# A change to a kernel

A Trainium2 kernel in raw Bass for eight cores. Each change is traced through the code before it is run; then its result is given, and at the end why.

## The inputs

From the reference program:

~~~python
kernel_name = 'mk_adaln_d2_jaxref_r8_97a993'
~~~

The reference program's inputs, by name, type and shape, before any split over the cores:

~~~text
L0_attn_seq: float32 [2, 1024, 128]
L0_attn_g_norm: float32 [128]
L0_attn_W_qkv: float32 [128, 3072]
L0_attn_W_out: float32 [1024, 128]
L0_attn_pm: float32 [2, 16, 16, 64]
L0_ffn_gate_w: float32 [64, 128]
L0_ffn_gate_bias: float32 [64]
L0_ffn_Wg: float32 [64, 88, 128]
L0_ffn_Wu: float32 [64, 88, 128]
L0_ffn_Wd: float32 [64, 128, 88]
L0_ffn_Sg: float32 [176, 128]
L0_ffn_Su: float32 [176, 128]
L0_ffn_Sd: float32 [128, 176]
L0_c: float32 [2, 128]
L0_wmod: float32 [128, 768]
L1_attn_norm_w: float32 [128]
L1_attn_op_w: float32 [128, 128]
L1_attn_op_b: float32 [128]
L1_attn_f_in_w: float32 [514, 64]
L1_attn_f_conv_w: float32 [384, 4]
L1_attn_f_conv_b: float32 [384]
L1_attn_f_dt_bias: float32 [2]
L1_attn_f_A_log: float32 [2]
L1_attn_f_D: float32 [2]
L1_attn_f_gnorm_w: float32 [128]
L1_attn_f_outp_w: float32 [64, 128]
L1_attn_b_in_w: float32 [514, 64]
L1_attn_b_conv_w: float32 [384, 4]
L1_attn_b_conv_b: float32 [384]
L1_attn_b_dt_bias: float32 [2]
L1_attn_b_A_log: float32 [2]
L1_attn_b_D: float32 [2]
L1_attn_b_gnorm_w: float32 [128]
L1_attn_b_outp_w: float32 [64, 128]
L1_ffn_w_router: float32 [128, 16]
L1_ffn_b_router: float32 [16]
L1_ffn_w1: float32 [512, 128]
L1_ffn_b1: float32 [512]
L1_ffn_w2: float32 [128, 512]
L1_ffn_b2: float32 [128]
L1_c: float32 [2, 128]
L1_wmod: float32 [128, 768]
~~~

## The kernel

This version passes the check below. Parts that the changes do not touch are left out, as marked.

~~~python
from contextlib import ExitStack
import numpy as np
import concourse.bass as bass
from concourse import mybir
F32 = mybir.dt.float32
F32R = mybir.dt.float32r
BF16 = mybir.dt.bfloat16
ALU = mybir.AluOpType
ACT = mybir.ActivationFunctionType
AX = mybir.AxisListType
P = 128
CORES, SPLIT_BATCH = 8, 2
BATCH, SEQ = 1, 1024
QUARTERS = CORES // SPLIT_BATCH
OWN = SEQ // QUARTERS
TOK = BATCH * SEQ
TILES = TOK // P
BLK = 256
# ... lines 19 to 23 left out
KEYS = SEG + PM
# ... lines 25 to 27 left out
QG = 4
UNITS = (ITER // P) * HEADS // QG
EXPERTS, FF, GROUPS, TOPG = 64, 88, 8, 4
GSIZE = EXPERTS // GROUPS
CHUNKS = EXPERTS * FF // P + 2
HD = 64
CONVPAD = 6
BLOCKS16, FBLK, FTOP = 16, 32, 4
# ... lines 36 to 40 left out
    def sb(name, shape, dt=F32):
        return ctx.enter_context(nc.sbuf_tensor(prefix + name, shape, dt))
# ... lines 43 to 47 left out
    def sem(name):
        return ctx.enter_context(nc.semaphore(prefix + name))
    return sb, ps, sem
def stage_start(nc, d, g):
    with ExitStack() as ctx:
        _, _, sem = alloc(nc, ctx)
        s_x, s_pad = sem("g_x"), sem("g_pad")
# ... lines 55 to 76 left out
        sb, ps, sem = alloc(nc, ctx)
# ... lines 78 to 237 left out
    a.maskb, a.identb = sb("maskb", [P, QG * KEYS], BF16), sb("identb", [P, P], BF16)
# ... lines 239 to 248 left out
def stage_attention(nc, d, g, a):
    with ExitStack() as ctx:
        sb, ps, sem = alloc(nc, ctx)
# ... lines 252 to 255 left out
        S = sb("S", [P, 2, 2, ITER])
# ... lines 257 to 261 left out
        PR = sb("PR", [P, 4, QG, KEYS])
        PT = sb("PT", [KEYS, 4, QG, P])
# ... lines 264 to 272 left out
        s_sc, s_mx, s_nm, s_exp, s_sum, s_rc, s_pr = (sem("a_" + n) for n in ("sc", "mx", "nm", "exp", "sum", "rc", "pr"))
        s_tr, s_ptev, s_av, s_oev, s_y, s_yev = (sem("a_" + n) for n in ("tr", "ptev", "av", "oev", "y", "yev"))
# ... lines 275 to 285 left out
        wo, pmk, maskb, identb, V = a.wo, a.pmk, a.maskb, a.identb, a.V
# ... lines 287 to 301 left out
        def _(pe):
            def scores(it, par, u):
# ... lines 304 to 307 left out
                bank = s_bank[:, u % 2, 0:QG * KEYS]
# ... lines 309 to 557 left out
RING, AHEAD, TBS = 4, 2, 2
# ... lines 559 to 564 left out
def stage_route(nc, d, g, r, e):
    with ExitStack() as ctx:
        sb, ps, sem = alloc(nc, ctx)
        gate, gbias = r.gate, r.gbias
        shape = [P, TILES, EXPERTS]
        HALF = TILES // 2
# ... lines 571 to 574 left out
        T8 = sb("T8", [P, TILES, 8])
        GM = sb("GM", [P, TILES, GROUPS])
        WS, WR = sb("WS", [P, TILES]), sb("WR", [P, TILES])
        RH = sb("RH", [P, TILES, EXPERTS], F32R)
        SP = sb("SP", [P, TILES, 2, EXPERTS])
        lg = ps.banks("lg", 2, HALF * EXPERTS).rearrange("p h (t e) -> p h t e", t=HALF)
        rt = ps("rt", [P, 2, 4, P])
        s_lg, s_sig, s_v, s_tr, s_ev, s_hl = (sem("r_" + n) for n in ("lg", "sig", "v", "tr", "ev", "hl"))
# ... lines 583 to 701 left out
def stage_experts(nc, d, g, e):
# ... lines 703 to 706 left out
    with ExitStack() as ctx:
        sb, ps, sem = alloc(nc, ctx)
        W, WH, WL = e.W, e.WH, e.WL
# ... lines 710 to 792 left out
        def _(act):
# ... lines 794 to 799 left out
            def high(U, j):
# ... lines 801 to 803 left out
                nc.scalar.activation(HHh[:, j, :], HH[:, j, :], ACT.Copy).then_inc(s_hi, 1)
            def take_sums(half):
                act.wait_ge(s_down, (half + 1) * CHUNKS * TBS)
                for tb in range(TBS):
                    nc.scalar.activation(g.Y[:, cols(half, tb)], acc[:, tb, :], ACT.Copy).then_inc(s_out, 1)
# ... lines 809 to 854 left out
        sb, _, _ = alloc(nc, ctx)
        g.RT = sb("RT", [P, TOK], F32R)
        g.Hh, g.Hl = sb("Hh", [P, TOK], F32R), sb("Hl", [P, TOK], F32R)
        _, ps, sem = alloc(nc, ctx)
# ... lines 859 to 869 left out
def mamba_loads(d, g, sb, sem):
# ... lines 871 to 880 left out
    for b in range(BATCH):
        t0, blocks = b * SEQ, (b + 1) * SEQ // BLK
# ... lines 883 to 889 left out
def stage_mamba_project(nc, g, m):
    with ExitStack() as ctx:
        sb, ps, sem = alloc(nc, ctx)
# ... lines 893 to 904 left out
        s_pad, s_wc, s_dt, s_v, s_act, s_job, s_ev, s_sum = (
            sem("p_" + n) for n in ("pad", "wc", "dt", "v", "act", "job", "ev", "sum"))
# ... lines 907 to 910 left out
        def blocks(eng, body):
# ... lines 912 to 954 left out
        def _(act):
            act.sem_inc(s_ev, 4)
            act.wait_ge(s_wc, 1)
            nc.scalar.activation(wch[:, :, :, :], wc[:, :, :, :], ACT.Copy).then_inc(s_wch, 1)
            act.wait_ge(s_pad, 5)
            for b in range(BATCH):
                act.wait_ge(m.s_u2[b], 64)
                for dr in range(DIRS):
                    nc.scalar.activation(U2h[:, dr, b, :], U2[:, dr, b, :], ACT.Copy).then_inc(s_u2h, 1)
# ... lines 964 to 1021 left out
def stage_mamba_scan(nc, g, m):
    SEQS, STEPS, SLOTS = DIRS * BATCH, SEQ // P, 4
    with ExitStack() as ctx:
        sb, ps, sem = alloc(nc, ctx)
# ... lines 1026 to 1038 left out
        (s_z, s_cp, s_ar, s_t, s_d, s_ed, s_bt, s_gm, s_dx, s_ds, s_mt, s_y, s_y1, s_y2, s_h1, s_h2, s_yt, s_yev) = (
            sem("s_" + n) for n in ("z", "cp", "ar", "t", "d", "ed", "bt", "gm", "dx", "ds", "mt", "y", "y1", "y2", "h1",
# ... lines 1041 to 1044 left out
        def tile(i, q):
            dr, b = q // BATCH, q % BATCH
            return i + b * STEPS if dr == 0 else i * -1 + (b * STEPS + STEPS - 1)
# ... lines 1048 to 1065 left out
        def _(act):
            nc.scalar.preload_act_table(ACT.Exp)
            def copy(i, q, U):
                if not early(U, SLOTS):
                    act.wait_ge(s_y, U - (SLOTS - 1))
                nc.scalar.activation(CP[:, U % SLOTS, :, :], m.XBC[:, q // BATCH, :, at(i, q)], ACT.Copy).then_inc(s_cp, 1)
            def body(i, q, U):
# ... lines 1073 to 1079 left out
                if not early(U, SLOTS):
                    act.wait_ge(s_mt, U - (SLOTS - 1))
                    act.wait_ge(s_y, U - (SLOTS - 1))
                nc.scalar.activation(ED[:, U % SLOTS, :, :], d_ps[:, q % 2, 0:2, :], ACT.Exp).then_inc(s_ed, 1)
                nc.scalar.activation(BT[:, U % SLOTS, :], d_ps[:, q % 2, 2, :], ACT.Copy).then_inc(s_bt, 1)
            def take_y(i, q, U):
                act.wait_ge(s_yt, U + 1)
                nc.scalar.activation(m.YB[:, q // BATCH, at(i, q)], yt_ps[:, q % 2, 0, :], ACT.Copy).then_inc(s_yev, 1)
# ... lines 1088 to 1093 left out
        def _(pool):
# ... lines 1095 to 1102 left out
            def body(i, q, U):
# ... lines 1104 to 1108 left out
                if not early(U):
                    pool.wait_ge(s_y, U - 1)
# ... lines 1111 to 1113 left out
        def _(pe):
# ... lines 1115 to 1128 left out
            def phase2(i, q, U):
                k = q % 2
                pe.wait_ge(s_mt, U + 1)
# ... lines 1132 to 1140 left out
                nc.tensor.matmul(y_ps[:, k, 2, :], BT[:, U % SLOTS, :], DS[:, k, :, :], start=True, stop=True).then_inc(s_y, 1)
# ... lines 1142 to 1161 left out
        def _(dve):
            nc.vector.memset(HST[:, :, :, :], 0.0).then_inc(s_z, 1)
            def body(i, q, U):
# ... lines 1165 to 1167 left out
                if not early(U):
                    dve.wait_ge(s_y, U - 1)
# ... lines 1170 to 1175 left out
                nc.vector.tensor_tensor(MT[:, k, :, :], ED[:, U % SLOTS, :, :], GM[:, k, :].unsqueeze(1).broadcast_to([P, 2, P]),
                                        ALU.mult).then_inc(s_mt, 1)
                if not early(U, 1):
                    result(*back(i, q, 1), U - 1)
            def result(i, q, U):
                k = q % 2
                dve.wait_ge(s_y, U + 1)
# ... lines 1183 to 1194 left out
def stage_mamba_output(nc, g, m):
    with ExitStack() as ctx:
        sb, ps, sem = alloc(nc, ctx)
# ... lines 1198 to 1253 left out
        def _(act):
# ... lines 1255 to 1263 left out
            def take_cat(n):
                blk = n // 2
                if n % 2:
# ... lines 1267 to 1269 left out
                    nc.scalar.activation(CAT[:, blk % 2, :], cat_ps[:, blk % 2, :], ACT.Copy).then_inc(s_cc, 1)
            steps((square, 0), (root, 1), (take_cat, 3))
        @block.gpsimd
        def _(pool):
# ... lines 1274 to 1277 left out
            def diagonal(n):
# ... lines 1279 to 1281 left out
                nc.gpsimd.tensor_tensor(DL[:, n % 2, :, :], g.ident[:, :].unsqueeze(1).broadcast_to([P, TB, P]),
                                        RL[:, n, :].unsqueeze(2).broadcast_to([P, TB, P]), ALU.mult).then_inc(s_dl, 1)
            steps((gate, 0), (diagonal, 2))
        @block.vector
        def _(dve):
# ... lines 1287 to 1290 left out
            def inverse(n):
# ... lines 1292 to 1299 left out
                nc.vector.tensor_tensor(DH[:, n % 2, :, :], g.ident[:, :].unsqueeze(1).broadcast_to([P, TB, P]),
                                        RH[:, n, :].unsqueeze(2).broadcast_to([P, TB, P]), ALU.mult).then_inc(s_r, 1)
# ... lines 1302 to 1316 left out
        sb, _, _ = alloc(nc, ctx)
# ... lines 1318 to 1327 left out
    f.wr, f.br = sb("wr", [P, BLOCKS16]), sb("br", [P, BLOCKS16])
    f.w1, f.b1, f.w2 = sb("w1", [P, HID1]), sb("b1", [P, HID1 // P]), sb("w2", [P, HID1 // P, P])
    f.w1h, f.w1l = (sb(n, [P, HID1], F32R) for n in ("w1h", "w1l"))
    f.sel, f.identb = sb("fsel", [BLOCKS16, HID1], BF16), sb("fidentb", [P, P], BF16)
    return f, [(f.wr[:, :], d["wr"]), (f.br[:, :], d["br"]), (f.w1[:, :], d["w1T"]), (f.b1[:, :], d["b1"]),
               (f.w2[:, :, :], d["w2T"]), (f.sel[:, :], d["self"]), (f.identb[:, :], d["identb"])]
def stage_ffn(nc, g, f, out):
    CH = HID1 // P
    with ExitStack() as ctx:
        sb, ps, sem = alloc(nc, ctx)
        wr, br, b1, w2, sel, identb = f.wr, f.br, f.b1, f.w2, f.sel, f.identb
        Hh, Hl = sb("fHh", [P, TOK], F32R), sb("fHl", [P, TOK], F32R)
        shape = [P, TILES, BLOCKS16]
        V, MX, SM, RC = sb("fV", shape), sb("fMX", [P, TILES]), sb("fSM", [P, TILES]), sb("fRC", [P, TILES])
        PA, PR = sb("PA", [P, TILES, BLOCKS16 + FTOP]), sb("fPR", [P, TILES, BLOCKS16 + FTOP])
        T8, MK = sb("fT8", [P, TILES, 8]), sb("MK", shape, BF16)
        MKT = sb("MKT", [BLOCKS16, TOK], BF16)
        HR = sb("HR", [P, CH, TOK])
        lg = ps("flg", [P, 512])
        mt_ps = ps("mt_ps", [BLOCKS16, 8, P], BF16)
        h_ps, y_ps = ps.banks("fh", 4, BLK), ps.banks("fy", 2, BLK)
        s_lg, s_v, s_exp, s_mt, s_mev, s_h, s_hr, s_mb, s_hm, s_y, s_yb, s_x, s_out = (
            sem("f_" + n) for n in ("lg", "v", "exp", "mt", "mev", "h", "hr", "mb", "hm", "y", "yb", "x", "out"))
# ... lines 1351 to 1355 left out
        def _(sp):
            sp.wait_ge(s_x, BLKS + QUARTERS)
# ... lines 1358 to 1360 left out
        def _(pe):
# ... lines 1362 to 1364 left out
            mm.then_inc(s_lg, 1)
            for J in range(JOBS):
                if J >= 4:
                    pe.wait_ge(s_hr, BLKS + J - 3)
                pe.wait_ge(s_v, J // CH + 1)
# ... lines 1370 to 1374 left out
            for half in range(BATCH):
                if half:
                    pe.wait_ge(s_mev, 1)
                for t in range(8):
                    mm = nc.tensor.transpose(mt_ps[:, t, :], MK[:, 8 * half + t, :], identb[:, :])
                mm.then_inc(s_mt, 1)
            for J in range(JOBS + 1):
                if J < JOBS:
                    pe.wait_ge(s_mev, J // (JOBS // BATCH) + 1)
                    if J == 0:
                        pe.wait_ge(s_hr, BLKS + JOBS)
                    if J >= 2:
                        pe.wait_ge(s_hm, J - 1)
                    nc.tensor.matmul(h_ps[:, 2 + J % 2, :], sel[:, (J % CH) * P:(J % CH + 1) * P], MKT[:, cols(J // CH)],
                                     start=True, stop=True).then_inc(s_mb, 1)
                if J >= 1:
                    K = J - 1
                    b, c = K // CH, K % CH
                    pe.wait_ge(s_hm, K + 1)
# ... lines 1394 to 1396 left out
                    if c == CH - 1:
                        mm.then_inc(s_y, 1)
        @block.scalar
        def _(act):
            nc.scalar.preload_act_table(ACT.Exp)
            for b in range(BLKS):
                nc.scalar.activation(Hh[:, cols(b)], g.H[:, cols(b)], ACT.Copy).then_inc(s_hr, 1)
            for J in range(JOBS):
                if J == 4:
                    act.wait_ge(s_v, BLKS + 3)
                    nc.scalar.activation(V[:, :, :], V[:, :, :], ACT.Exp).then_inc(s_exp, 1)
                act.wait_ge(s_h, J + 1)
                nc.scalar.activation(HR[:, J % CH, cols(J // CH)], h_ps[:, J % 4, :], ACT.Relu,
                                     bias=b1[:, J % CH:J % CH + 1]).then_inc(s_hr, 1)
            for half in range(BATCH):
                act.wait_ge(s_mt, half + 1)
                nc.scalar.activation(MKT[:, half * SEQ:(half + 1) * SEQ].rearrange("e (t k) -> e t k", t=8),
                                     mt_ps[:, :, :], ACT.Copy).then_inc(s_mev, 1)
            for b in range(BLKS):
                act.wait_ge(s_y, b + 1)
                nc.scalar.activation(g.Y[:, cols(b)], y_ps[:, b % 2, :], ACT.Identity, bias=g.vec["b2"]).then_inc(s_yb, 1)
        @block.vector
        def _(dve):
# ... lines 1420 to 1426 left out
            for b in range(BLKS):
                dve.wait_ge(s_hr, b + 1)
                step(nc.vector.tensor_tensor(Hl[:, cols(b)], g.H[:, cols(b)], Hh[:, cols(b)], ALU.subtract), wait=False)
            over = lambda t: t[:, :].unsqueeze(2).broadcast_to(shape)
            dve.wait_ge(s_lg, 1)
# ... lines 1432 to 1438 left out
            dve.wait_ge(s_exp, 1)
# ... lines 1440 to 1442 left out
            for t in range(TILES):
                step(nc.vector.max(T8[:, t, :], PA[:, t, :]), wait=(t == TILES - 1))
            for t in range(TILES):
                step(nc.vector.match_replace(PR[:, t, :], T8[:, t, :], PA[:, t, :], -1.0), wait=(t == TILES - 1))
            step(nc.vector.tensor_scalar(MK[:, :, :], PR[:, :, 0:BLOCKS16], -1.0, None, ALU.is_equal))
            assert n == FFN_STEPS, n
            for J in range(JOBS):
                at = HR[:, J % CH, cols(J // CH)]
                dve.wait_ge(s_mb, J + 1)
                dve.wait_ge(s_hr, BLKS + J + 1)
                nc.vector.tensor_tensor(at, at, h_ps[:, 2 + J % 2, :], ALU.mult).then_inc(s_hm, 1)
            for b in range(BLKS):
                batch = b * BLK // SEQ
                dve.wait_ge(s_yb, b + 1)
                nc.vector.scalar_tensor_tensor(out=g.X[:, cols(b)], in0=g.Y[:, cols(b)],
                                               scalar=g.mod[:, 1, 5, batch:batch + 1], in1=g.X[:, cols(b)],
                                               op0=ALU.mult, op1=ALU.add).then_inc(s_x, 1)
            for q in range(QUARTERS):
                dve.wait_ge(s_x, BLKS + q)
                quarter = g.X[:, q * OWN:(q + 1) * OWN]
                if q == 0:
                    nc.vector.tensor_scalar(g.H[:, 0:OWN], quarter, g.mine[:, 0:1], None, ALU.mult).then_inc(s_x, 1)
                else:
                    nc.vector.scalar_tensor_tensor(out=g.H[:, 0:OWN], in0=quarter, scalar=g.mine[:, q:q + 1],
                                                   in1=g.H[:, 0:OWN], op0=ALU.mult, op1=ALU.add).then_inc(s_x, 1)
# ... lines 1468 to 1471 left out
        sb, _, _ = alloc(nc, ctx)
# ... lines 1473 to 1496 left out
WIN = OWN + 2 * HALO
WT = 88
WTILES = WIN // WT
# ... lines 1500 to 1511 left out
def window_start(d, g, nc, w, a):
    n = SPAN
    sb, sem = a.sb, a.sem
# ... lines 1515 to 1520 left out
    s_x, s_c, s_id, s_vec, s_silu, s_first, s_dve, s_one = (
# ... lines 1522 to 1524 left out
    def sync_program(sp):
        sp.dma_start(a.X0[:, :], d["x_span"]).then_inc(s_x, 16)
        sp.dma_start(g.center[:, :], d["center"]).then_inc(s_x, 16)
# ... lines 1528 to 1534 left out
        sp.dma_start(a.identb[:, :], d["identb"]).then_inc(a.s_mask, 16)
# ... lines 1536 to 1564 left out
    def tensor_program(pe):
# ... lines 1566 to 1579 left out
        pe.wait_ge(s_x, 32)
        nc.tensor.matmul(d_ps, g.center[:, :], a.X0[:, :], start=True, stop=True).then_inc(s_d, 1)
# ... lines 1582 to 1624 left out
    a.sb, a.sem = sb, sem
# ... lines 1626 to 1629 left out
    a.mask, a.identb = sb("amask", [P, 2 * KEYS + HALO_KEYS + PM], BF16), sb("identb", [P, P], BF16)
# ... lines 1631 to 1641 left out
def window_attention(nc, g, w, a, e, prefetch):
    STEPS, QUARTER, HALO_STEP, RING = 9, 4, 7, 3
# ... lines 1644 to 1651 left out
    HK = HALO_KEYS + PM
    with ExitStack() as ctx:
        sb, _, sem = alloc(nc, ctx, "own_")
        TURNS = 4
        T, S = sb("T", [P, TURNS, SPAN]), sb("S", [P, TURNS, SPAN])
# ... lines 1657 to 1660 left out
        PR, PT = sb("PR", [P, RING, QG * KEYS]), sb("PT", [HK, RING, QG, P])
# ... lines 1662 to 1665 left out
        s_sc, s_mn, s_exp, s_sum, s_rc, s_pr = (sem("a_" + n) for n in ("sc", "mn", "exp", "sum", "rc", "pr"))
        s_tr, s_ptev, s_av, s_oev, s_y = (sem("a_" + n) for n in ("tr", "ptev", "av", "oev", "y"))
# ... lines 1668 to 1705 left out
        def _(pe):
# ... lines 1707 to 1721 left out
            def scores(s):
# ... lines 1723 to 1733 left out
                if s >= 1:
                    pe.wait_ge(s_exp, s - 1 if s - 1 == HALO_STEP else s)
# ... lines 1736 to 1837 left out
            project_out(3, STEPS).then_inc(s_y, 1)
        @block.vector
        def _(dve):
# ... lines 1841 to 1857 left out
            def normalise(s):
                k, keys = heads(s), HK if s == HALO_STEP else KEYS
                dve.wait_ge(s_exp, s + 1)
# ... lines 1861 to 1864 left out
                nc.vector.tensor_tensor(probabilities(s), probabilities(s),
                                        RC[:, s % 2, 0:k].unsqueeze(2).broadcast_to([P, k, keys]), ALU.mult).then_inc(s_pr, 1)
# ... lines 1867 to 1894 left out
            dve.wait_ge(s_y, 1)
# ... lines 1896 to 1930 left out
        def _(act):
            def take_v(k):
                v, c = V_PARTS[k]
                act.wait_ge(s_v, k + 1)
                if c == 2:
                    nc.scalar.activation(Vh[0:HALO_KEYS, BANK * v:BANK * (v + 1)], v_bank[0:HALO_KEYS, :], ACT.Copy).then_inc(s_vev, 1)
                    return
                for half in range(2):
                    nc.scalar.activation(V[0:SEG, 2 * c + half, BANK * v:BANK * (v + 1)], v_bank[SEG * half:SEG * (half + 1), :],
                                         ACT.Copy).then_inc(s_vev, 1)
            def take_pt(s):
# ... lines 1942 to 1945 left out
                nc.scalar.activation(PT[0:keys, s % RING, 0:heads(s), :],
                                     pt_bank[0:keys, s % 2, 0:P * heads(s)].rearrange("k (j p) -> k j p", p=P), ACT.Copy).then_inc(s_ptev, 1)
            def take_o(s):
                act.wait_ge(s_av, s + 1)
                if s == HALO_STEP:
                    ends = OT[:, :, :].rearrange("p c (i e) -> p c i e", e=HALO)[:, :, 0:WIN // HALO:WIN // HALO - 1, :]
                    nc.scalar.activation(ends, o_bank[:, 0:2 * HALO * PAIRS].rearrange("p (c i e) -> p c i e", i=2, e=HALO),
                                         ACT.Copy).then_inc(s_oev, 1)
                    return
                q, t = unit(s)
                nc.scalar.activation(OT[:, 2 * q:2 * q + 2, HALO + P * t:HALO + P * (t + 1)], o_bank[:, 0:2 * P].rearrange("p (c k) -> p c k", c=2),
                                     ACT.Copy).then_inc(s_oev, 1)
# ... lines 1958 to 1960 left out
            nc.scalar.activation(Kh[:, :, HALO_KEYS:HK], a.pmk[:, :, :], ACT.Copy, scale=-(DH ** -0.5)).then_inc(s_pm, 1)
            for k in range(V_AHEAD):
                take_v(k)
            def exponents(s):
# ... lines 1965 to 1973 left out
                ins.then_inc(s_exp, 1)
            def round_weights(first, count):
                for c in range(first, first + count):
                    act.wait_ge(e.s_w[e.load_of[c]], 16)
                    nc.scalar.activation(e.WH[:, c, :, :], e.W[:, c, 0:2, :], ACT.Copy).then_inc(e.s_wh, 1)
# ... lines 1979 to 1996 left out
            nc.scalar.activation(g.mod[:, :, :, :], mod_ps, ACT.Copy).then_inc(s_gate, 1)
# ... lines 1998 to 2021 left out
def window_moe_buffers(nc, d, sb, sem):
# ... lines 2023 to 2025 left out
    e.sel = sb("esel", [EXPERTS, SPREADS * P])
# ... lines 2027 to 2029 left out
    small = [(e.gate[:, :], d["gateT"], e.s_small), (e.gbias[:, :], d["gbias"], e.s_small), (e.sel[:, :], d["spread"], e.s_small)]
# ... lines 2031 to 2040 left out
def window_experts(nc, d, g, w, e, m, f):
    n, RING, T = WIN, DEPTH + 4, WT
    shape = [T, WTILES, EXPERTS]
    with ExitStack() as ctx:
        sb, ps, sem = alloc(nc, ctx, "own_")
        D, XN, SQ = (sb("w1" + k, [P, n]) for k in ("D", "XN", "SQ"))
# ... lines 2047 to 2054 left out
        T8, WS, WR = sb("T8", [T, WTILES, 8]), sb("WS", [T, WTILES]), sb("WR", [T, WTILES])
# ... lines 2056 to 2060 left out
        lg = lr_ps[0:T, 0:WTILES * EXPERTS].rearrange("p (t e) -> p t e", t=WTILES)
# ... lines 2062 to 2066 left out
        s_d, s_sq, s_ms, s_root, s_inv, s_r, s_ap = (sem("w1" + k) for k in ("d", "sq", "ms", "root", "inv", "r", "ap"))
        s_hf, s_high, s_low = sem("r_hf"), sem("r_high"), sem("r_low")
        s_lg, s_sig, s_v, s_route, s_tr, s_rt, s_sp, s_rb = (sem("r_" + k) for k in ("lg", "sig", "v", "route", "tr", "rt", "sp", "rb"))
# ... lines 2070 to 2083 left out
        def _(act):
# ... lines 2085 to 2091 left out
            act.wait_ge(s_lg, 1)
            nc.scalar.activation(SC[:, :, :], lg, ACT.Sigmoid).then_inc(s_sig, 1)
            nc.scalar.preload_act_table(ACT.Silu)
            def round_weights(c):
# ... lines 2096 to 2098 left out
                nc.scalar.activation(e.WH[:, c % SPLIT_SLOTS, :, :], loaded(c, slice(0, 2)), ACT.Copy).then_inc(e.s_wh, 1)
            for c in range(CHUNKS):
# ... lines 2101 to 2104 left out
                if c < LEAD:
                    act.wait_ge(s_u, c + 1)
                    nc.scalar.activation(TP[:, c, :], u_ps[:, c % 3, :], ACT.Copy).then_inc(s_uc, 1)
                if c == LEAD:
                    act.wait_ge(s_tr, 1)
                    nc.scalar.activation(RT[:, :], rt, ACT.Copy).then_inc(s_rt, 1)
                if c in spread_steps:
                    q = spread_steps.index(c)
                    act.wait_ge(s_sp, q + 1)
                    nc.scalar.activation(RB[:, q, :], spread, ACT.Copy).then_inc(s_rb, 1)
# ... lines 2115 to 2210 left out
        def _(pe):
# ... lines 2212 to 2224 left out
            def spread_routes(q):
# ... lines 2226 to 2228 left out
                nc.tensor.matmul(spread, e.sel[:, q * P:(q + 1) * P], RT[:, :], start=True, stop=True).then_inc(s_sp, 1)
            def down(c):
# ... lines 2231 to 2234 left out
                nc.tensor.matmul(acc[:, 0:n], loaded(c, 2), TP[:, c % RING, :], start=c == 0, stop=c == CHUNKS - 1,
                                 skip_group_check=True).then_inc(s_down, 1)
            fill(nc, g, acc[:, :], FILL[0])
            nc.tensor.matmul(d_ps, g.center[:, :], w.X[:, :], start=True, stop=True).then_inc(s_d, 1)
# ... lines 2239 to 2252 left out
            for t in range(WTILES):
                mm = nc.tensor.matmul(lg[:, t, :], w.H[:, t * T:(t + 1) * T], e.gate[:, :], start=True, stop=True)
            mm.then_inc(s_lg, 1)
# ... lines 2256 to 2266 left out
OTILES = OWN // P
# ... lines 2268 to 2277 left out
             (m.cb[:, :, :], d["cb"]), (m.dtb[:, :], d["dtb"]), (m.al[:, :], d["alog"]), (m.skip[:, :], d["skip"]),
             (m.wp[:, :], d["wps"]), (m.op[:, :], d["opT"]), (m.exists[:, :], d["exists"])]
    m.loads = len(pairs)
    return m, [(dst, src, m.s_load) for dst, src in pairs]
def window_ffn_buffers(d, sb, sem):
# ... lines 2283 to 2295 stand in the diff
        W, T, WS, n, TS, CH = WIN, WT, WTILES, OWN, OTILES, HID1 // P
        shape = [P, TS, 4]
        D, XN, SQ = (sb("w2" + k, [P, W]) for k in ("D", "XN", "SQ"))
        ST, R, IDM = sb("w2ST", [T, 2, WS]), sb("w2R", [T, 2, WS]), sb("IDM", [T, WS, T])
        ZTG, ZO, ZC = (sb(k, [P, DIRS, P]) for k in ("ZTG", "ZO", "ZC"))
# ... lines 2301 to 2306 left out
        per = [P, DIRS, TS, 2]
        S, S2, WT2 = sb("S_tok", per), sb("S2_tok", per), sb("WT2", per)
        MS, OST, OR = (sb(k, [P, DIRS, TS]) for k in ("oMS", "oST", "oR"))
        XH, XF = sb("XH", [P, n]), sb("XF", [P, n])
        D3, XN3, SQ3 = (sb("w3" + k, [P, n]) for k in ("D", "XN", "SQ"))
        ST3, R3 = sb("w3ST", [P, TS]), sb("w3R", [P, TS])
        w1a, wra, b1s, brs, gb2 = sb("w1a", [P, HID1]), sb("wra", [P, BLOCKS16]), sb("b1s", [P, CH]), sb("brs", [P, BLOCKS16]), sb("gb2", [P, 1])
# ... lines 2314 to 2321 stand in the diff
        ms_ps = (small[0:T, 0:WS], small[0:T, WS:2 * WS])
        zt_ps = (bank[3][:, 0:P], bank[4][:, 0:P])
        zz_ps = bank[5][:, :].rearrange("p (d k f) -> p d k f", d=DIRS, k=2)
# ... lines 2325 to 2337 stand in the diff
        s_dt, s_v, s_act, s_job, s_ev, s_half, s_xh, s_bcp, s_bc, s_xz, s_y2q, s_y2, s_more = (
            sem("p_" + k) for k in ("dt", "v", "act", "job", "ev", "half", "xh", "bcp", "bc", "xz", "y2q", "y2", "more"))
# ... lines 2340 to 2347 stand in the diff
        shift3, scale3, gate3 = (g.mod[:, 1, k, 0:1] for k in range(3, 6))
        def flag(engine):
            return nc.values_load(g.general[0:1, 0:1], engines=[engine.engine], min_val=0, max_val=1)
        def job(J, dr):
            return bank[2 * (J % 3) + dr][:, 0:n]
# ... lines 2353 to 2356 left out
        def tile(t):
            return slice(t * P, (t + 1) * P)
        def sync_program(sp):
            sp.wait_ge(s_general, 1)
            g.is_general["sync"] = flag(nc.sync)
            sp.wait_ge(s_x, 1)
            sp.dma_start(out, w.XO[:, :]).then_inc(g.s_out, 16)
        def gpsimd_program(pool):
# ... lines 2365 to 2369 left out
            nc.gpsimd.tensor_tensor(wra[:, :], f.wr[:, :], scale3.broadcast_to([P, BLOCKS16]), ALU.mult).then_inc(s_wa, 1)
            nc.gpsimd.tensor_tensor(w1a[:, :], f.w1[:, :], scale3.broadcast_to([P, HID1]), ALU.mult).then_inc(s_wa, 1)
            pool.wait_ge(s_general, 1)
            g.is_general["gpsimd"] = flag(nc.gpsimd)
        def tensor_program(pe):
            def pad(k):
                fill(nc, g, spare[:, :], TAIL_FILL[k])
# ... lines 2377 to 2389 left out
            pad(0)
            nc.tensor.matmul(d_ps, g.center[:, :], w.X[:, :], start=True, stop=True).then_inc(s_d, 1)
# ... lines 2392 to 2394 left out
            pad(1)
            mean_squares(0)
            pad(2)
            over_features(0)
            pe.wait_ge(s_ztg, DIRS)
            for dr in range(DIRS):
                for k, right in enumerate((g.ident, g.center)):
                    mm = nc.tensor.matmul(zz_ps[:, dr, k, :], ZTG[:, dr, :], right[:, :], start=True, stop=True)
            mm.then_inc(s_zz, 1)
            pad(3)
            mean_squares(1)
            pad(4)
            over_features(1)
            pad(5)
            pe.wait_ge(s_u, 1)
            for t in range(TS):
                mm = nc.tensor.matmul(dt_ps[:, t, :], w.U[:, HALO + t * P:HALO + (t + 1) * P], m.wdt[:, :], start=True, stop=True)
            mm.then_inc(s_dt, 1)
            for J, c in enumerate(JOBS):
# ... lines 2414 to 2419 left out
                        mm = nc.tensor.matmul(job(J, dr), m.wz[rows(dr), :], w.U[rows(dr), OWN_AT], start=True, stop=True)
                else:
                    for k in range(TAPS):
                        for dr in range(DIRS):
                            at = first_tap(dr, k)
# ... lines 2425 to 2449 stand in the diff
                    for h in range(2):
                        mm = nc.tensor.matmul(w_ps[dr][rows(h), tile(t)], WT2[:, dr, t, h:h + 1].broadcast_to([P, HD]), g.ident[:, :],
                                              start=True, stop=True)
                mm.then_inc(s_wb, 1)
            for dr in range(DIRS):
                pe.wait_ge(s_yn, dr + 1)
                mm = nc.tensor.matmul(d3_ps, ZC[:, dr, :], YN[:, dr, :], start=False, stop=(dr == DIRS - 1), skip_group_check=True)
            mm.then_inc(s_d3, 1)
            for dr in range(DIRS):
                mm = nc.tensor.matmul(o_ps, ZO[:, dr, :], YN[:, dr, :], start=(dr == 0), stop=(dr == DIRS - 1))
            mm.then_inc(s_o, 1)
            pe.wait_ge(s_sq3, 1)
# ... lines 2462 to 2475 stand in the diff
                mm = nc.tensor.matmul(lg_ps[:, t, :], XN3[:, tile(t)], wra[:, :], start=True, stop=True)
# ... lines 2477 to 2491 stand in the diff
                pe.wait_ge(s_hm, c + 1)
                mm = nc.tensor.matmul(y_ps, f.w2[:, c, :], HR[:, c, :], start=(c == 0), stop=(c == CH - 1))
            mm.then_inc(s_y, 1)
        def scalar_program(act):
            act.wait_ge(s_d, 1)
# ... lines 2497 to 2527 left out
            nc.scalar.activation(SQ3[:, :], d3_ps, ACT.Square).then_inc(s_sq3, 1)
            act.wait_ge(s_ms3, 1)
            nc.scalar.activation(ST3[:, :], ms3_ps, ACT.Sqrt, bias=g.eps5).then_inc(s_st3, 1)
            nc.scalar.preload_act_table(ACT.Exp)
            act.wait_ge(s_l, 1)
            nc.scalar.activation(V[:, :, :], V[:, :, :], ACT.Exp).then_inc(s_exp, 1)
# ... lines 2534 to 2541 stand in the diff
            done = 0
            def step(ins):
                nonlocal done
                ins.then_inc(s_v, 1)
                done += 1
                dve.wait_ge(s_v, done)
            nc.vector.tensor_tensor(IDM[:, :, :], g.ident[0:T, 0:T].unsqueeze(1).broadcast_to([T, WS, T]),
                                    m.exists[:, :].unsqueeze(2).broadcast_to([T, WS, T]), ALU.mult).then_inc(s_idm, 1)
# ... lines 2550 to 2569 left out
            step(nc.vector.tensor_tensor(VV[:, :, :], dt_ps, m.dtb[:, :].unsqueeze(1).broadcast_to(shape), ALU.add))
# ... lines 2571 to 2575 left out
            step(nc.vector.tensor_scalar(IZ[:, :, :], DD[:, :, :], 0.0, None, ALU.is_equal))
# ... lines 2577 to 2584 left out
            step(nc.vector.tensor_scalar(XH[:, :], w.H[:, OWN_AT], g.vec["op_b"], gate, ALU.add, ALU.mult))
            nc.vector.tensor_tensor(XH[:, :], XH[:, :], w.X[:, OWN_AT], ALU.add).then_inc(s_xh, 1)
            dve.wait_ge(s_xh, 1)
            nc.vector.tensor_scalar(XF[:, :], XH[:, :], gb2[:, :], None, ALU.add).then_inc(s_xh, 1)
# ... lines 2589 to 2595 left out
            step(nc.vector.tensor_tensor(S[:, :, :, :], DT[:, :, :].rearrange("p t (d h) -> p d t h", d=DIRS),
                                         bc_ps.unsqueeze(3).broadcast_to(per), ALU.mult))
            step(nc.vector.tensor_tensor(S[:, :, :, :], S[:, :, :, :],
                                         m.skip[:, :].rearrange("p (d h) -> p d h", d=DIRS).unsqueeze(2).broadcast_to(per), ALU.add))
            step(nc.vector.tensor_tensor(S2[:, :, :, :], S[:, :, :, :], S[:, :, :, :], ALU.mult))
            dve.wait_ge(s_y2, 1)
# ... lines 2602 to 2616 stand in the diff
                                                in1=A[:, :].unsqueeze(1).broadcast_to(shape), op0=ALU.mult, op1=ALU.mult))
            step(nc.vector.tensor_scalar(KEPT[:, :, :], AA[:, :, :], CARRY_GONE, None, ALU.is_le))
            step(nc.vector.tensor_reduce(BAD[:, :], KEPT[:, :, :].rearrange("p t k -> p (t k)"), AX.X, ALU.min))
            nc.vector.tensor_scalar(BAD[:, :], BAD[:, :], -1.0, 1.0, ALU.mult, ALU.add).then_inc(s_flag, 1)
            dve.wait_ge(s_sq3, 1)
            nc.vector.tensor_copy(D3[:, :], d3_ps)
# ... lines 2623 to 2627 left out
            dve.wait_ge(s_xh, 2)
            nc.vector.tensor_tensor(w.XO[:, :], XF[:, :], o_ps, ALU.add).then_inc(s_x3, 1)
            dve.wait_ge(s_bad, 1)
            step(nc.vector.tensor_scalar(F[:, 0:1], bad_ps, 1.0, None, ALU.min))
            nc.vector.tensor_copy(g.general[:, :], F[:, 0:1]).then_inc(s_general, 1)
            dve.wait_ge(s_more, 2)
            marked = FTOP
            def mark(ins):
                nonlocal marked
                ins.then_inc(s_fv, 1)
                marked += 1
                dve.wait_ge(s_fv, marked)
            over = lambda t: t[:, :].unsqueeze(2).broadcast_to(routes)
            dve.wait_ge(s_lg, 1)
            mark(nc.vector.tensor_tensor(V[:, :, :], lg_ps, brs[:, :].unsqueeze(1).broadcast_to(routes), ALU.add))
            mark(nc.vector.tensor_reduce(MX[:, :], V[:, :, :], AX.X, ALU.max))
            nc.vector.tensor_tensor(V[:, :, :], V[:, :, :], over(MX), ALU.subtract).then_inc(s_l, 1)
            dve.wait_ge(s_exp, 1)
            mark(nc.vector.tensor_reduce(SM[:, :], V[:, :, :], AX.X, ALU.add))
            mark(nc.vector.reciprocal(RC[:, :], SM[:, :]))
            mark(nc.vector.tensor_tensor(PA[:, :, 0:BLOCKS16], V[:, :, :], over(RC), ALU.mult))
            for t in range(TS):
# ... lines 2650 to 2656 stand in the diff
                nc.vector.tensor_tensor(HR[:, c, :], HR[:, c, :], mask_ps, ALU.mult).then_inc(s_hm, 1)
            dve.wait_ge(s_x3, 1)
            dve.wait_ge(s_y, 1)
            nc.vector.scalar_tensor_tensor(out=w.XO[:, :], in0=y_ps, scalar=gate3, in1=w.XO[:, :], op0=ALU.mult, op1=ALU.add).then_inc(s_x, 1)
            dve.wait_ge(s_general, 1)
# ... lines 2662 to 2669 left out
        sb, _, sem = alloc(nc, top, "own_")
# ... lines 2671 to 2688 left out
def program(nc, d, out):
    with ExitStack() as ctx:
        sb, _, sem = alloc(nc, ctx)
        g = Shared()
        g.mod, g.vecs = sb("mod", [P, 2, 6, BATCH]), sb("vecs", [P, len(VECS)])
        g.ident, g.center, g.ones = (sb(n, [P, P]) for n in ("ident", "center", "ones"))
# ... lines 2695 to 2703 left out
        for name, engine in (("tensor", nc.tensor), ("scalar", nc.scalar), ("vector", nc.vector), ("gpsimd", nc.gpsimd), ("sync", nc.sync)):
            engine.br_cond(g.is_general[name] < 1, on_true="no_general_path", on_false="general_path")
        with nc.body("general_path"):
# ... lines 2707 to 2711 left out
            nc.br("no_general_path")
        nc.switch_bb("no_general_path")
        nc.sync.wait_ge(g.s_out, 16)
def constants():
    def bits(a):
        return np.ascontiguousarray((np.ascontiguousarray(a, np.float32).view(np.uint32) >> 16).astype(np.uint16))
    inv = (1.0 / np.float32(10000.0) ** (np.arange(0, DH, 2, dtype=np.float32) / np.float32(DH))).astype(np.float32)
    ang = np.repeat(np.arange(SEQ, dtype=np.float32)[:, None] * inv, 2, axis=-1)
    sign = np.where(np.arange(DH) % 2 == 0, np.float32(-1), np.float32(1))
# ... lines 2721 to 2728 left out
    pm, before, behind = j >= SEG + HALO, (j >= 2 * HALO) | (j <= ends), (j >= HALO) & (j <= HALO + ends)
    halo = np.concatenate([pm | before, pm | behind])
    maskw = np.concatenate([-mask, -mask, np.where(halo, 0.0, BIG)], 1)
    tri = np.stack([r <= c, r > c, r >= c, r < c], axis=1)
    sel = np.zeros((CHUNKS, P, P), np.float32)
    for ch in range(CHUNKS - 2):
        e = (ch * P + np.arange(P)) // FF
        sel[ch, e, np.arange(P)] = sel[ch, EXPERTS + e, np.arange(P)] = 1
    self_ = np.repeat(np.eye(BLOCKS16, dtype=np.float32), FBLK, axis=1)
    eye = np.eye(P, dtype=np.float32)
# ... lines 2739 to 2745 stand in the diff
    L["wmod"] = np.stack([a["L0_wmod"], a["L1_wmod"]], 1)
    L["vecs"] = np.stack([a["L0_attn_g_norm"], a["L1_attn_norm_w"], a["L1_attn_op_b"], a["L1_ffn_b2"],
                          a["L1_attn_f_gnorm_w"], a["L1_attn_b_gnorm_w"],
                          np.repeat(a["L1_attn_f_D"], HD), np.repeat(a["L1_attn_b_D"], HD)], 1)
    w = a["L0_attn_W_qkv"]
# ... lines 2751 to 2759 left out
    def hidden(e, s, spread=False):
        if spread:
            e = e.reshape(SPREADS, EXPERTS // SPREADS, PER_SPREAD, -1, P).transpose(0, 2, 1, 3, 4)
        s = np.concatenate([s.reshape(2, FF, P), np.zeros((2, P - FF, P), s.dtype)], 1)
# ... lines 2764 to 2769 left out
    L["w4"] = np.stack([wg.transpose(0, 2, 1), wu.transpose(0, 2, 1), wd, sel], 2).reshape(CHUNKS, P, 4 * P)
# ... lines 2771 to 2773 left out
    L["wz"] = np.stack([np.concatenate([m[:, 0:P], np.zeros((HD, P), m.dtype)]) for m in inw], 1)
    L["wxs"] = np.concatenate([m[:, P:4 * P] for m in inw])
    L["wzw"] = np.concatenate([m[:, 0:P] for m in inw])
    wdt = np.zeros((P, 4), np.float32)
# ... lines 2778 to 2780 left out
    L["cw"] = np.stack([np.stack([np.repeat(m[[3 - 2 * q, 2 - 2 * q]], HD, axis=0) for q in range(2)], 1) for m in cw], 1)
    L["cws"] = np.concatenate([np.repeat(m[None], HD, axis=0) for m in cw])
# ... lines 2783 to 2789 left out
    L["wr"] = a["L1_ffn_w_router"]
    L["br"] = np.broadcast_to(a["L1_ffn_b_router"], (P, BLOCKS16))
    order = np.arange(HID1).reshape(BLOCKS16, HID1 // P, P // BLOCKS16).transpose(1, 0, 2).reshape(-1)
# ... lines 2793 to 2827 left out
~~~

## The check

Each version is built for the chip and then run in the instruction-level simulator with its race detector on. The run must end, and the outputs must be finite and agree with the reference within bounds. A version can fail by a data race, a semaphore race, a deadlock, NaN or inf, wrong values, a read of memory that it has not written, or a refusal by the build. The simulator fills memory that was never written with NaN and refuses most reads of bytes that still belong to an earlier tile. The race detector takes semaphore waits and drains, with what follows from them, as order. Queue order serves between TensorE's matmuls and transposes, except in the row-tile case below; on another engine it does not order a compute instruction's write after an earlier compute instruction's read, whatever the distance. It also counts as data races, when nothing orders them, two engines on one PSUM bank and 32-partition quadrant, reads included; two matmuls from different row tiles of one tiling mode into one bank and quadrant; and two Pool instructions in which different Q7 cores both read or both write the same 16 partitions, the cores being counted from each operand's start partition. A wait on an engine's compute instruction covers its earlier compute instructions. Most reads of SBUF or PSUM bytes last written under another tensor's name are refused, padding included.

## Change 1, to the kernel above

~~~diff
--- before.py
+++ after.py
@@ -2283,13 +2283,13 @@
     f = Shared()
     f.wr, f.br = sb("wr", [P, BLOCKS16]), sb("br", [P, BLOCKS16])
     f.w1, f.b1, f.w2 = sb("w1", [P, HID1]), sb("b1", [P, HID1 // P]), sb("w2", [P, HID1 // P, P])
-    f.sel, f.identb = sb("fsel", [BLOCKS16, P], BF16), sb("fidentb", [P, P], BF16)
+    f.identb = sb("fidentb", [P, P], BF16)
     f.s_load = sem("f_load")
     pairs = [(f.wr[:, :], d["wr"]), (f.br[:, :], d["br"]), (f.w1[:, :], d["w1s"]), (f.b1[:, :], d["b1s"]),
-             (f.w2[:, :, :], d["w2s"]), (f.sel[:, :], d["blocks"]), (f.identb[:, :], d["identb"])]
+             (f.w2[:, :, :], d["w2s"]), (f.identb[:, :], d["identb"])]
     f.loads = len(pairs)
     return f, [(dst, src, f.s_load) for dst, src in pairs]
-TAIL_FILL = (1, 1, 2, 1, 2, 4, 3, 4, 2, 2, 1, 6)
+TAIL_FILL = (1, 1, 2, 1, 2, 4, 2, 2, 6)
 def window_tail(nc, g, w, m, f, out):
     with ExitStack() as ctx:
         sb, ps, sem = alloc(nc, ctx, "own_")
@@ -2314,8 +2314,8 @@
         routes = [P, TS, BLOCKS16]
         V, MX, SM, RC = sb("fV", routes), sb("fMX", [P, TS]), sb("fSM", [P, TS]), sb("fRC", [P, TS])
         PA, PR = (sb(k, [P, TS, BLOCKS16 + FTOP]) for k in ("PA", "fPR"))
-        T8, MK = sb("fT8", [P, TS, 8]), sb("MK", routes, BF16)
-        MKT, HR = sb("MKT", [BLOCKS16, TS, P], BF16), sb("HR", [P, CH, n])
+        T8, MK = sb("fT8", [P, TS, 8]), sb("MK", [P, TS, P], BF16)
+        HR = sb("HR", [P, CH, n])
         bank = [ps(f"tail{k}", [P, BANK]) for k in range(6)]
         small, spare = ps("tail_small", [P, BANK]), ps("tail_spare", [P, BANK])
         d_ps, r_ps = bank[0][:, 0:W], (bank[1][:, 0:W], bank[2][:, 0:W])
@@ -2325,13 +2325,12 @@
         dt_ps = small[:, 8:8 + 4 * TS].rearrange("p (t k) -> p t k", k=4)
         bc_ps = bank[3][:, 16:16 + DIRS * TS].rearrange("p (d t) -> p d t", d=DIRS)
         y2_ps = small[:, 24:24 + 2 * DIRS * TS].rearrange("p (d t h) -> p d t h", d=DIRS, h=2)
-        bad_ps, b1_ps, br_ps = small[0:1, 40:41], bank[3][:, 44:44 + CH], bank[3][:, 48:48 + BLOCKS16]
+        bad_ps, b1_ps, br_ps = small[0:1, 40:41], bank[5][:, 44:44 + CH], bank[5][:, 48:48 + BLOCKS16]
         ms3_ps = small[:, 64:64 + TS]
         w_ps, d3_ps, o_ps = (spare[:, 0:n], bank[4][:, 0:n]), bank[2][:, 0:n], bank[3][:, 0:n]
         r3_ps = bank[0][:, 0:n]
         lg_ps = bank[1][:, 0:TS * BLOCKS16].rearrange("p (t e) -> p t e", t=TS)
         y_ps, mask_ps = bank[1][:, 0:n], bank[3][:, 0:n]
-        mt_ps = small[0:BLOCKS16, 128:128 + TS * P // 2].bitcast(BF16).rearrange("e (t k) -> e t k", t=TS)
         h_ps = (bank[4][:, 0:n], bank[5][:, 0:n], bank[2][:, 0:n], bank[0][:, 0:n])
         s_d, s_sq, s_ms, s_root, s_inv, s_r, s_ap, s_h, s_u, s_idm, s_zt, s_ztg, s_zz, s_zev = (
             sem("w2" + k) for k in ("d", "sq", "ms", "root", "inv", "r", "ap", "h", "u", "idm", "zt", "ztg", "zz", "zev"))
@@ -2340,8 +2339,8 @@
         s_oms, s_ost, s_wt, s_wb, s_yn, s_flag, s_bad = (sem("p_" + k) for k in ("oms", "ost", "wt", "wb", "yn", "flag", "bad"))
         s_d3, s_o, s_sq3, s_ms3, s_st3, s_r3, s_sp3, s_xn3, s_x3, s_wa = (
             sem("w3" + k) for k in ("d", "o", "sq", "ms", "st", "r", "sp", "xn", "x3", "wa"))
-        s_lg, s_fv, s_l, s_exp, s_mk, s_mt, s_mev, s_hp, s_hr, s_mb, s_hm, s_y, s_x = (
-            sem("f_" + k) for k in ("lg", "v", "l", "exp", "mk", "mt", "mev", "h", "hr", "mb", "hm", "y", "x"))
+        s_lg, s_fv, s_l, s_exp, s_mk, s_hp, s_hr, s_mb, s_hm, s_y, s_x = (
+            sem("f_" + k) for k in ("lg", "v", "l", "exp", "mk", "h", "hr", "mb", "hm", "y", "x"))
         s_general = sem("general")
         JOBS = (1, 2, 0, 3)
         shift, scale, gate = (g.mod[:, 1, k, 0:1] for k in range(3))
@@ -2425,25 +2424,23 @@
                             mm = nc.tensor.matmul(job(J, dr), m.wc[rows(dr), k, c * P:(c + 1) * P], w.U[rows(dr), at:at + n],
                                                   start=(k == 0), stop=(k == TAPS - 1), skip_group_check=True)
                 mm.then_inc(s_job, 1)
-            pe.wait_ge(s_xh, 1)
             pe.wait_ge(s_ev, 2 * DIRS)
-            nc.tensor.matmul(d3_ps, g.center[:, :], XH[:, :], start=True, stop=False, skip_group_check=True)
-            for c in range(CH):
-                nc.tensor.matmul(b1_ps[:, c:c + 1], f.w1[:, c * P:(c + 1) * P], shift3, start=True, stop=True)
-            nc.tensor.matmul(br_ps, shift3.broadcast_to([P, P]), f.wr[:, :], start=True, stop=True).then_inc(s_more, 1)
             for dr in range(DIRS):
                 pe.wait_ge(s_bcp, dr + 1)
                 for t in range(TS):
                     mm = nc.tensor.matmul(bc_ps[:, dr, t:t + 1], BC[:, dr, tile(t)], g.ones[:, 0:1], start=True, stop=True)
             mm.then_inc(s_bc, 1)
-            pad(6)
+            pe.wait_ge(s_xh, 1)
+            nc.tensor.matmul(d3_ps, g.center[:, :], XH[:, :], start=True, stop=False, skip_group_check=True)
             pe.wait_ge(s_half, 3)
             for dr in range(DIRS):
                 pe.wait_ge(s_y2q, dr + 1)
                 for t in range(TS):
                     mm = nc.tensor.matmul(y2_ps[:, dr, t, :], XZ2[:, dr, tile(t)], half[:, :], start=True, stop=True)
             mm.then_inc(s_y2, 1)
-            pad(7)
+            for c in range(CH):
+                nc.tensor.matmul(b1_ps[:, c:c + 1], f.w1[:, c * P:(c + 1) * P], shift3, start=True, stop=True)
+            nc.tensor.matmul(br_ps, shift3.broadcast_to([P, P]), f.wr[:, :], start=True, stop=True).then_inc(s_more, 1)
             pe.wait_ge(s_wt, 1)
             for dr in range(DIRS):
                 for t in range(TS):
@@ -2462,14 +2459,14 @@
             for t in range(TS):
                 mm = nc.tensor.matmul(ms3_ps[:, t:t + 1], SQ3[:, tile(t)], g.mean_col[:, :], start=True, stop=True)
             mm.then_inc(s_ms3, 1)
-            pad(8)
+            pad(6)
             pe.wait_ge(s_r3, 1)
             for t in range(TS):
                 mm = nc.tensor.matmul(r3_ps[:, tile(t)], R3[:, t:t + 1].broadcast_to([P, P]), g.ident[:, :], start=True, stop=True)
             mm.then_inc(s_sp3, 1)
             pe.wait_ge(s_flag, 1)
             nc.tensor.matmul(bad_ps, BAD[:, :], g.ones[:, 0:1], start=True, stop=True).then_inc(s_bad, 1)
-            pad(9)
+            pad(7)
             pe.wait_ge(s_wa, 2)
             pe.wait_ge(s_xn3, 1)
             for t in range(TS):
@@ -2477,15 +2474,13 @@
             mm.then_inc(s_lg, 1)
             for c in range(CH):
                 nc.tensor.matmul(h_ps[c], w1a[:, c * P:(c + 1) * P], XN3[:, :], start=True, stop=True).then_inc(s_hp, 1)
-            pad(11)
+            pad(8)
             pe.wait_ge(s_mk, 1)
+            pe.wait_ge(s_x3, 1)
             for t in range(TS):
-                mm = nc.tensor.transpose(mt_ps[:, t, :], MK[:, t, :], f.identb[:, :])
-            mm.then_inc(s_mt, 1)
-            pad(10)
-            pe.wait_ge(s_mev, 1)
-            pe.wait_ge(s_x3, 1)
-            nc.tensor.matmul(mask_ps, f.sel[:, :], MKT[:, :, :].rearrange("e t k -> e (t k)"), start=True, stop=True).then_inc(s_mb, 1)
+                mm = nc.tensor.matmul(mask_ps[:, tile(t)], MK[:, t, :], f.identb[:, :],
+                                      start=True, stop=True)
+            mm.then_inc(s_mb, 1)
             pe.wait_ge(s_general, 1)
             g.is_general["tensor"] = flag(nc.tensor)
             for c in range(CH):
@@ -2534,8 +2529,6 @@
             for c in range(CH):
                 act.wait_ge(s_hp, c + 1)
                 nc.scalar.activation(HR[:, c, :], h_ps[c], ACT.Relu, bias=b1s[:, c:c + 1]).then_inc(s_hr, 1)
-            act.wait_ge(s_mt, 1)
-            nc.scalar.activation(MKT[:, :, :], mt_ps[:, :, :], ACT.Copy).then_inc(s_mev, 1)
             act.wait_ge(s_general, 1)
             g.is_general["scalar"] = flag(nc.scalar)
         def vector_program(dve):
@@ -2602,15 +2595,15 @@
             nc.vector.tensor_tensor(S2[:, :, :, :], S2[:, :, :, :], y2_ps, ALU.mult).then_inc(s_oms, 1)
             dve.wait_ge(s_oms, 1)
             nc.vector.tensor_tensor(MS[:, :, :], S2[:, :, :, 0], S2[:, :, :, 1], ALU.add).then_inc(s_oms, 1)
-            dve.wait_ge(s_more, 1)
-            nc.vector.tensor_tensor(b1s[:, :], f.b1[:, :], b1_ps, ALU.add)
-            nc.vector.tensor_tensor(brs[:, :], f.br[:, :], br_ps, ALU.add).then_inc(s_more, 1)
             dve.wait_ge(s_ost, 1)
             step(nc.vector.reciprocal(OR[:, :, :], OST[:, :, :]))
             nc.vector.tensor_tensor(WT2[:, :, :, :], S[:, :, :, :], OR[:, :, :].unsqueeze(3).broadcast_to(per), ALU.mult).then_inc(s_wt, 1)
             for dr in range(DIRS):
                 dve.wait_ge(s_wb, dr + 1)
                 nc.vector.tensor_tensor(YN[:, dr, :], XZ[:, dr, :], w_ps[dr], ALU.mult).then_inc(s_yn, 1)
+            dve.wait_ge(s_more, 1)
+            nc.vector.tensor_tensor(b1s[:, :], f.b1[:, :], b1_ps, ALU.add)
+            nc.vector.tensor_tensor(brs[:, :], f.br[:, :], br_ps, ALU.add).then_inc(s_more, 1)
             for k in range(FTOP):
                 nc.vector.memset(PA[:, :, BLOCKS16 + k:BLOCKS16 + k + 1], 2.0 + k).then_inc(s_fv, 1)
             step(nc.vector.scalar_tensor_tensor(out=AA[:, :, :], in0=DT[:, :, :], scalar=-1.0,
@@ -2650,7 +2643,8 @@
                 mark(nc.vector.max(T8[:, t, :], PA[:, t, :]))
             for t in range(TS):
                 mark(nc.vector.match_replace(PR[:, t, :], T8[:, t, :], PA[:, t, :], -1.0))
-            nc.vector.tensor_scalar(MK[:, :, :], PR[:, :, 0:BLOCKS16], -1.0, None, ALU.is_equal).then_inc(s_mk, 1)
+            nc.vector.tensor_scalar(MK[:, :, :].rearrange("p t (e r) -> p t e r", e=BLOCKS16),
+                                    PR[:, :, 0:BLOCKS16].unsqueeze(3).broadcast_to([P, TS, BLOCKS16, P // BLOCKS16]), -1.0, None, ALU.is_equal).then_inc(s_mk, 1)
             dve.wait_ge(s_mb, 1)
             for c in range(CH):
                 dve.wait_ge(s_hr, c + 1)
@@ -2739,7 +2733,7 @@
     f = lambda a: np.ascontiguousarray(a, np.float32)
     return {"cs": f(cs), "rope": f(rope), "spread": f(np.repeat(np.eye(EXPERTS), P * SPREADS // EXPERTS, axis=1)), "maskw": bits(maskw), "maskb": bits(np.tile(mask, (1, QG))), "identb": bits(eye), "ident": eye,
             "center": f(eye - np.float32(1 / P)), "tri": f(tri), "sel": f(sel),
-            "self": bits(self_), "blocks": bits(np.repeat(np.eye(BLOCKS16, dtype=np.float32), P // BLOCKS16, axis=1))}
+            "self": bits(self_)}
 def layouts(x, sel):
     a = {k: np.asarray(v) for k, v in x.items()}
     L = {}
~~~

### Trace

1. Hunks in order.
 - `window_ffn_buffers`: `f.sel` and its load go.
 - `TAIL_FILL` shrinks from 12 entries to 9.
 - `MK` becomes `[P, TS, P]` BF16, and `MKT` goes.
 - `b1_ps` and `br_ps` move from `bank[3]` to `bank[5]`, and `mt_ps` in `small` goes.
 - `s_mt` and `s_mev` go.
 - TensorE: the bc group runs before d3, and the b1/br group runs after y2. Two pads go there.
 - TensorE: pads are renumbered. The transposes and the selector matmul become two matmuls into `mask_ps`.
 - ScalarE: the `MKT` copy goes.
 - VectorE: the `b1s`/`brs` adds move behind the `YN` loop, and `MK` is written through a broadcast.
 - `constants`: `"blocks"` goes.

2. Names removed. `f.loads = len(pairs)` drops from 7 to 6 with the list. The printed tail has no `f.sel`, `MKT`, `mt_ps`, `s_mt` or `s_mev` left. The general path loads `d["self"]`, which stays in `constants`. How `d` is declared is left out. SBUF per partition: `fsel` gives back 256 B and `MKT` 512 B, while `MK` grows from 64 B to 512 B. The total falls.

3. Pads. The new tuple is (1,1,2,1,2,4,2,2,6). `pad(0)` to `pad(5)` keep their values. `pad(6)`=2 was old 8, `pad(7)`=2 was old 9, `pad(8)`=6 was old 11. The highest index is 8, the last of nine entries. Pads write `spare`, whose data region is `w_ps[0]`. The first pad after it is `pad(6)`, behind `pe.wait_ge(s_yn, dr + 1)` for dr 0 and 1, so VectorE's read of `spare` is finished.

4. Does the bc group in bank 3 now start too early? Jobs use `bank[2 * (J % 3) + dr]`: J=0 banks 0,1; J=1 banks 2,3; J=2 banks 4,5; J=3 banks 0,1. `pe.wait_ge(s_ev, 2 * DIRS)` asks for 4, the evacuations of J=0 and J=1, and still stands before the group. Bank 3's `zt_ps` use precedes J=1. The old code put b1 into bank 3 behind `s_xh` as well, so `s_xh` might have covered a read there. The printed users of bank 3 before this point are only zt and J=1, and the latter is covered by `s_ev`. The evacuation lines are left out.

5. Does losing the early `s_xh` wait hurt another bank? y2 writes `small`, where VectorE read `dt_ps`. `pe.wait_ge(s_xh, 1)` now stands before d3, and y2 follows it. VectorE's `VV` step precedes `XH` in its stream, so that read is complete. d3 in bank 2 has both waits in front of it, as it needs.

6. The open d3 group starts in bank 2 with `start=True, stop=False` and resumes with `start=False`. A start in the same bank between them would clear its bits, as the Trainium skill states on its PSUM page. In between come y2 (`small`), b1/br (bank 5) and w_ps (`spare`, bank 4). None is bank 2, so the partial sum survives.

7. Is bank 5 free when b1 is written? It holds J=2, dr=1, and `s_ev >= 4` does not cover that. `JOBS = (1, 2, 0, 3)` makes J=2 the c=0 part. Before b1, TensorE waits for `s_y2q` 1 and 2, i.e. both halves of `XZ2`. The lines that build `XZ` are left out. The layouts give `wz` as a separate weight with its own matmul branch, and `YN` multiplies `XZ` by the weight of the skip and dt terms, so `XZ` is the x part times the gated z. It cannot exist for dr=1 until bank 5 has been evacuated. Waits carry that order to TensorE. `w_ps[1]` in bank 4 stands on the same kind of chain.

8. Bank 5 afterwards. VectorE reads it after `dve.wait_ge(s_more, 1)`, now behind `YN`. TensorE meanwhile writes banks 4, 2, 3, `small` and 0. The next write to bank 5 is `h_ps[1]`. Before that stands `pe.wait_ge(s_flag, 1)`. `s_flag` is raised by VectorE after the `b1s` and `brs` adds, and a wait covers that engine's earlier instructions. Both reads are finished. Columns 44:48 (CH=4) and 48:64 are disjoint and within 512.

9. Readers of `b1s` and `brs`. ScalarE's Relu reads `b1s` after `s_hp`, which TensorE raises after the `s_flag` wait. VectorE reads `brs` after `dve.wait_ge(s_more, 2)`, and the second increment is the `brs` add itself. Only 1 then 2 are reached, from TensorE then VectorE, so neither wait can be met by a wrong increment.

10. Can the moved waits form a cycle? TensorE raises `s_more` before it waits for `s_wt`. VectorE raises `s_wt`, waits for `s_wb`, raises `s_yn`, then waits for `s_more`, already issued. The bc group needs `s_bcp`, made from jobs 0 and 1, not from d3 or `XH`. VectorE waits for `s_bc` before S, and TensorE reaches it earlier than before. bc and y2 need nothing from the b1 group. No cycle appears.

11. The new `MK` write. `PR[:, :, 0:16]` gives [P,2,16], unsqueezed and broadcast to [P,2,16,8]; the output view `(e r)` is [P,2,16,8] with r=8. All 256 elements per partition are written. VectorE takes three free dims here, as `tensor_tensor` does in the `per` operands. `match_replace` is completed by `mark`, which waits. Output is 0 or 1 in bf16, exact.

12. The mask matmul. `out[m, n] = sum_k MK[k, t, m] * I[k, n] = MK[n, t, m]`: feature m on partitions, token n in columns. Old selector: `np.repeat(eye(16), 8, axis=1)`, block e = m // 8. New `(e r)` with r=8: column m belongs to e = m // 8. m=0 gives 0, m=60 gives 7, m=127 gives 15 both ways. For t=1 the columns are 128:256. Both operands are bf16, K=M=N=128, fp32 output in one bank. The second `start=True` clears bits, not data, and nothing accumulates here.

13. Bank 3 for `mask_ps`: VectorE's `o_ps` read raises `s_x3`, and `pe.wait_ge(s_x3, 1)` stands before the matmuls. VectorE raised `s_x3` before `MK`, so waiting for `s_mk` first is harmless. `s_mb` is raised on the last matmul, and TensorE completes matmuls in order, so both halves are ready at `dve.wait_ge(s_mb, 1)`. ScalarE meanwhile reads banks 4, 5, 2, 0, never 3.

14. `f.identb` was already read by the old transposes. The load wait sits in left-out lines, and `f.w1`, on the same semaphore, is read earlier on TensorE.

15. Weighing: no fault follows from the printed lines. The riskiest access is the b1/br write into bank 5, closed by `pe.wait_ge(s_y2q, dr + 1)` in front and by `pe.wait_ge(s_flag, 1)` behind. What remains is the unseen evacuation code. The forecast is a pass.

Verdict before the run: it passes the check (chance of passing: 87 in 100).

### Result

The version passed the check.

## Why change 1 passed

A near version failed with a data race:

~~~text
PsumBankConflict: PSUM bank conflict (core 0): PE WRITE(own_tail3) and the earlier DVE READ(own_tail3) both use PSUM bank 3, partitions 0-31, and nothing orders them: the earlier instruction is DVE instruction #254 and engine PE is only synchronized with DVE instructions through #253.
Prior Instruction I-2549 : DVE TensorTensor wait:S[own_p_bc]>=1 out=[dt.float32@own_S_tok_set:[[8, 128], [1, 8]]] in=[dt.float32@own_DT_set:[[8, 128], [2, 2], [4, 2], [1, 2]], dt.float32@own_tail3_set+16:[[512, 128], [1, 4], [0, 2]]] op=AluOpType.mult  update:S[own_p_v]++1
[cut]
~~~

From that version to this one:

~~~diff
--- before.py
+++ after.py
@@ -2326,5 +2326,5 @@
         bc_ps = bank[3][:, 16:16 + DIRS * TS].rearrange("p (d t) -> p d t", d=DIRS)
         y2_ps = small[:, 24:24 + 2 * DIRS * TS].rearrange("p (d t h) -> p d t h", d=DIRS, h=2)
-        bad_ps, b1_ps, br_ps = small[0:1, 40:41], bank[3][:, 44:44 + CH], bank[3][:, 48:48 + BLOCKS16]
+        bad_ps, b1_ps, br_ps = small[0:1, 40:41], bank[5][:, 44:44 + CH], bank[5][:, 48:48 + BLOCKS16]
         ms3_ps = small[:, 64:64 + TS]
         w_ps, d3_ps, o_ps = (spare[:, 0:n], bank[4][:, 0:n]), bank[2][:, 0:n], bank[3][:, 0:n]
~~~

The easiest place to break was the `b1_ps`/`br_ps` write, which now comes after the bc group. VectorE reads `bc_ps` in `bank[3]` to form `S`. In the kernel before the change TensorE wrote b1 and br before the bc group, so that read still lay ahead. After the move TensorE waits for `s_xh`, `s_half` and `s_y2q`, and the near run shows that none of these orders the `S` read.

The near version kept `bank[3]`. Its message names the DVE TensorTensor that writes `own_S_tok_set` and reads `own_tail3` from element 16. TensorE is synchronised with VectorE only through #253, and the reader is #254. The PE instruction is cut off, but the one line that differs moves only `b1_ps` and `br_ps`, and with it the conflict goes. The write therefore belongs to the b1/br group, whose first matmul is b1's; `o_ps`, the next printed `bank[3]` write, stands behind the `s_yn` waits. The columns are disjoint, but the rule, from the check and the PSUM page, goes by bank and quadrant.

`bank[5][:, 44:44 + CH], bank[5][:, 48:48 + BLOCKS16]` removes that pair. Bank 5 last held job J=2, dr=1. Its evacuation lines are left out, and the detector reported no conflict there. Afterwards `pe.wait_ge(s_flag, 1)` stands before `h_ps[1]`, and VectorE raises `s_flag` after both adds have read the bank. Neither version has been run on a chip.

The trace in hindsight. The forecast was right. Steps 7 and 8 decided it, closing bank 5 in front and behind. The trace never asked why b1 left bank 3, so the `S` read of `bc_ps` against a moved b1 write, the near version's fault, goes unnamed. Step 8 is incomplete: "writes banks 4, 2, 3, `small` and 0" omits `spare`, which holds `w_ps[0]` and the `pad(6)` fill; its conclusion on bank 5 stands. The other counts recompute correctly.

Step 7 inferred how `XZ` is built from left-out lines, and steps 4 and 14 leaned on unseen evacuations and a load wait. The pass settles these for the simulator's detector.

To carry over. When a matmul group is moved later on TensorE past another group in the same PSUM bank, check that a TensorE wait covers the other engine's read of that bank, even at disjoint columns. If the group is given another bank instead, check that bank's last reader and its next writer.
